# Modulated transformer block with chunked decayed delta-rule attention and an MLP

A Trainium2 kernel in raw Bass, and a series of changes to it. Each change is traced through the code, then its result is given.

A setup block computes the modulation rows, broadcasts them over the partitions with selector matmuls, builds the decay tables and starts to turn the weight slots into `w_hi`. `main` then handles two batches of 128 tokens per step; the MLP of one step is interleaved with the attention of the next, and the compute engines walk the same list `mixed`. In the first step no MLP runs yet, so its places in the list are used for the remaining weight slots: `act` makes `w_hi` with `high_part`, `dve` compares with `differs`, and `sp` refills the four `wst` buffers. A flag from these comparisons chooses between a program that uses `w_hi` and a general one that streams the full weights. Inside a block the order between engines comes from explicit semaphores; most of those in `main` count per step.

## The inputs

The reference program's inputs, by name, type and shape:

~~~text
L0_attn_out: float32 [4, 2048, 256]
L0_attn_Ww: float32 [256, 256]
L0_attn_Wr: float32 [256, 256]
L0_attn_decay: float32 [4]
L0_attn_log_alpha: float32 [4]
L0_ffn_w1_w: float32 [1024, 256]
L0_ffn_w1_s: float32 [1024]
L0_ffn_w2_w: float32 [1024, 256]
L0_ffn_w2_s: float32 [1024]
L0_ffn_h1_w: float32 [1024, 1024]
L0_ffn_h1_s: float32 [1024]
L0_ffn_h2_w: float32 [1024, 1024]
L0_ffn_h2_s: float32 [1024]
L0_ffn_w3_w: float32 [256, 1024]
L0_ffn_w3_s: float32 [256]
L0_c: float32 [4, 256]
L0_wmod: float32 [256, 1536]
~~~

## The kernel

This version passes the check below. Parts that the changes do not touch are left out, as marked.

~~~python
from contextlib import ExitStack
import numpy as np
import concourse.bass as bass
from concourse import mybir
F32 = mybir.dt.float32
F32R = mybir.dt.float32r
I32 = mybir.dt.int32
ACT = mybir.ActivationFunctionType
ALU = mybir.AluOpType
AX = mybir.AxisListType
P = 128
B, T, D = 4, 2048, 256
H, DH, C = 4, 64, 64
HID = 1024
KT = D // P
HK = HID // P
NB = 2
NG = B // NB
NP = NB * (H // 2)
STEPS = (T // P) * NG
TOK = NB * P
LEVELS = 6
HB = C // 2
EPS = 1e-5
# ... lines 25 to 28 left out
BLOCKS = BLK_W3 + HK * KT
SLOT = 8
SLOTS = BLOCKS // SLOT
STAGES = 4
EARLY = 3 * STAGES
CO_ID, CO_EYE = 0, P
CO_MASK = CO_EYE + HB
CO_UP = CO_MASK + LEVELS * C
CO_DIST = CO_UP + C
CO_TURN = CO_DIST + 1
CO_ROW = CO_TURN + P
CO_BLK = CO_ROW + P
CO_E = CO_BLK + 2
CO_N = CO_E + 1
# ... lines 43 to 62 left out
def selectors():
    return np.repeat(np.eye(B, dtype=np.float32), P, axis=1)
def half(k):
    return slice(C * k, C * k + C)
def adaln_block(nc, x, wts, wv, wr, wmod, cT, scales, s3, decay, const, sel, out):
    pow_dram = nc.dram_tensor("decay_powers", (H, P), F32, kind="Internal").ap()
    with ExitStack() as ctx:
        def sb(name, shape, dt=F32, c=ctx):
            return c.enter_context(nc.sbuf_tensor(name, [P] + list(shape), dt))
        def sem(name):
            return ctx.enter_context(nc.semaphore(name))
        def sems(name, n):
            return [sem(f"{name}{i}") for i in range(n)]
        duo = [ctx.enter_context(nc.psum_tensor(f"duo{i}", [P, 2, 512], F32)) for i in range(2)]
        solo = [ctx.enter_context(nc.psum_tensor(f"solo{i}", [P, 512], F32)) for i in range(2)]
        mlp = [ctx.enter_context(nc.psum_tensor(f"mlp{i}", [P, 512], F32)) for i in range(2)]
# ... lines 79 to 101 left out
        act_lo = [sb(f"act_lo{i}", [HK, TOK], F32R) for i in range(2)]
        slot_diff = sb("slot_diff", [SLOTS])
        any_diff = sb("any_diff", [1])
        row_diff = sb("row_diff", [1])
        x_in = sem("x_in")
        decay_in, const_in, c_in, small_in, wst_in = sem("decay_in"), sem("const_in"), sem("c_in"), sem("small_in"), sems("wst_in", STAGES)
        hi_done, diff_done, row_done, gate_done, spread = sem("hi_done"), sem("diff_done"), sem("row_done"), sem("gate_done"), sems("spread", 2)
        exp_ready, gamma_mid, gamma_ready, pow_ready = sem("exp_ready"), sem("gamma_mid"), sem("gamma_ready"), sem("pow_ready")
        pow_turned, pow_row, pow_out, pow_in, pow_full = sem("pow_turned"), sem("pow_row"), sem("pow_out"), sem("pow_in"), sem("pow_full")
# ... lines 111 to 113 left out
        def load_slot(sp, u):
            if u >= STAGES:
                sp.wait_ge(diff_done, u - STAGES + 1)
            sp.dma_start(wst[u % STAGES][:], wts[u]).then_inc(wst_in[u % STAGES], 16)
        def high_part(act, u):
            act.wait_ge(wst_in[u % STAGES], 16 * (u // STAGES + 1))
            act.copy(w_hi[:, SLOT * u:SLOT * (u + 1), :], wst[u % STAGES][:].rearrange("p (b n) -> p b n", n=P)).then_inc(hi_done, 1)
        def differs(dve, u):
            dve.wait_ge(hi_done, u + 1)
            if u > 0:
                dve.wait_ge(diff_done, u)
            dve.scalar_tensor_tensor(diff[:], wst[u % STAGES][:], 1.0,
                                     w_hi[:, SLOT * u:SLOT * (u + 1), :].bitcast(F32).rearrange("p b n -> p (b n)"),
                                     ALU.mult, ALU.not_equal, accum_out=slot_diff[:, u:u + 1]).then_inc(diff_done, 1)
        with ExitStack() as tmp:
            wmod_sb = sb("wmod_sb", [KT, 6 * D], F32, tmp)
            cT_sb = sb("cT_sb", [KT, B], F32, tmp)
            scT = sb("scT", [KT, B], F32, tmp)
            s3_sb = sb("s3_sb", [D], F32, tmp)
            sel_sb = sb("sel_sb", [B, P], F32, tmp)
            row = sb("row", [4, D], F32, tmp)
            sgn = sb("sgn", [2, D], F32, tmp)
            mag = sb("mag", [2, D], F32, tmp)
            NPAIR = H // 2
            dec = sb("dec", [NPAIR + H + NPAIR], F32, tmp)
            gam = sb("gam", [NPAIR + H + NPAIR], F32, tmp)
            edec = sb("edec", [NPAIR + H + NPAIR], F32, tmp)
            powers = sb("powers", [H], F32, tmp)
            pow_row_sb = sb("pow_row_sb", [P], F32, tmp)
            hank = sb("hank", [H, C], F32, tmp)
            DEC_PAIR, DEC_ALL, DEC_ALPHA = slice(0, NPAIR), slice(NPAIR, NPAIR + H), slice(NPAIR + H, NPAIR + H + NPAIR)
            with nc.Block() as block:
                @block.sync
                def _(sp):
                    sp.dma_start(dec[:], decay).then_inc(decay_in, 16)
                    sp.dma_start(con[:], const).then_inc(const_in, 16)
                    sp.dma_start(xin[:], x[0:NB, 0:P, :].rearrange("b p d -> p b d")).then_inc(x_in, 16)
                    sp.dma_start(wst[0][:], wts[0]).then_inc(wst_in[0], 16)
                    sp.wait_ge(pow_row, 1)
                    sp.dma_start(pow_dram, pow_row_sb[0:H, :]).then_inc(pow_out, 16)
# ... lines 154 to 158 left out
                    for s in range(2, STAGES):
                        sp.dma_start(wst[s][:], wts[s]).then_inc(wst_in[s], 16)
                    for u in range(STAGES, EARLY + STAGES):
                        load_slot(sp, u)
                @block.scalar
                def _(act):
                    for dst, src in ((cT_sb[:], cT), (wmod_sb[:], wmod)):
                        act.dma_start(dst, src).then_inc(c_in, 16)
                    for dst, src in ((s3_sb[0:B], s3), (sel_sb[0:B], sel.rearrange("b (a p) -> b a p", p=P)), (scale_sb[:], scales),
                                     (wv_sb[:], wv), (wr_sb[:], wr)):
                        act.dma_start(dst, src).then_inc(small_in, 16)
# ... lines 170 to 173 left out
                    for b in range(B):
                        act.wait_ge(mod_spread, b + 1)
                        act.copy(mods[:, b, 0:2, :], duo[b % 2][:, 0, :].rearrange("p (k d) -> p k d", k=2)).then_inc(spread[0], 1)
                        for u in range(STAGES + 2 * b, STAGES + 2 * b + 2):
                            high_part(act, u)
# ... lines 179 to 195 left out
                def _(dve):
# ... lines 197 to 216 left out
                    def modulation():
                        lo_bank, mid_bank, hi_bank = duo[0][0:B, 0, :], duo[0][0:B, 1, :], duo[1][0:B, 0, :]
                        dve.wait_ge(mod_full, 1)
                        dve.tensor_copy(row[0:B, 0, :], lo_bank[:, 0:D])
                        dve.tensor_scalar(row[0:B, 1, :], lo_bank[:, D:2 * D], 1.0, None, ALU.add)
                        dve.tensor_copy(row[0:B, 2, :], mid_bank[:, 0:D])
                        dve.tensor_copy(row[0:B, 3, :], hi_bank[:, D:2 * D]).then_inc(row_done, 1)
                        g = row[0:B, 2:4, :]
                        dve.wait_ge(row_done, 1)
                        dve.tensor_scalar(sgn[0:B], g, 0.0, 2.0, ALU.is_ge, ALU.mult)
                        dve.scalar_tensor_tensor(mag[0:B], g, -1.0, g, ALU.mult, ALU.max).then_inc(gate_done, 1)
                        dve.wait_ge(gate_done, 1)
                        dve.tensor_scalar(sgn[0:B], sgn[0:B], -1.0, None, ALU.add)
                        dve.tensor_scalar(mag[0:B], mag[0:B], 0.25, None, ALU.max).then_inc(gate_done, 1)
                        dve.wait_ge(gate_done, 2)
                        dve.tensor_tensor(g, mag[0:B], sgn[0:B], ALU.mult).then_inc(gate_done, 1)
                        dve.wait_ge(gate_done, 3)
                        dve.wait_ge(small_in, 5 * 16)
                        dve.tensor_tensor(row[0:B, 3, :], row[0:B, 3, :], s3_sb[0:B, :], ALU.mult).then_inc(gate_done, 1)
                        dve.wait_ge(col_full, 1)
                        for k in range(KT):
                            dve.tensor_copy(sbm[:, k, :], mlp[0][:, B * k:B * k + B])
                            dve.tensor_scalar(cb1[:, k, :], mlp[0][:, B * (KT + k):B * (KT + k + 1)], 1.0, None, ALU.add)
                    for u in range(2):
                        differs(dve, u)
                    modulation()
                    for u in range(2, STAGES):
                        differs(dve, u)
                    tables()
                    for b in range(B):
                        dve.wait_ge(mod_spread, b + 1)
                        dve.tensor_copy(mods[:, b, 2:4, :], duo[b % 2][:, 1, :].rearrange("p (k d) -> p k d", k=2)).then_inc(spread[1], 1)
                        for u in range(STAGES + 2 * b, STAGES + 2 * b + 2):
                            differs(dve, u)
                    for h in range(NPAIR):
                        dve.tensor_scalar(wr_sb[:, h, :], wr_sb[:, h, :], gam[:, NPAIR + H + h:NPAIR + H + h + 1], None, ALU.mult)
                @block.tensor
                def _(pe):
                    pe.wait_ge(pow_ready, 1)
                    pe.transpose(solo[1][0:H, 0:P], powers[:], con[:, CO_ID:CO_ID + P]).then_inc(pow_turned, 1)
                    pe.wait_ge(silu_done, 1)
                    for i, bank in enumerate((duo[0][0:B, 0, :], duo[0][0:B, 1, :], duo[1][0:B, 0, :])):
                        for k in range(KT):
                            mm = pe.matmul(bank, scT[:, k, :], wmod_sb[:, k, 2 * D * i:2 * D * (i + 1)], start=k == 0, stop=k == KT - 1)
                    mm.then_inc(mod_full, 1)
                    for q in range(2 * KT):
                        for k in range(KT):
                            mm = pe.matmul(mlp[0][:, B * q:B * q + B], wmod_sb[:, k, 3 * D + q * P:3 * D + (q + 1) * P],
                                           scT[:, k, :], start=k == 0, stop=k == KT - 1)
                    mm.then_inc(col_full, 1)
                    pe.wait_ge(pow_in, 32)
                    flat = hank[:].rearrange("p h n -> p (h n)")
                    pe.matmul(solo[0][:, 0:H * C], con[:, CO_TURN:CO_TURN + P], flat, start=True, stop=True).then_inc(pow_full, 1)
                    pe.matmul(solo[1][:, 0:H * C], con[:, CO_ROW:CO_ROW + P], flat, start=True, stop=True).then_inc(pow_full, 1)
                    pe.wait_ge(gate_done, 4)
                    for b in range(B):
                        if b >= 2:
                            for i in range(2):
                                pe.wait_ge(spread[i], b - 1)
                        for i in range(2):
                            mm = pe.matmul(duo[b % 2][:, i, :], sel_sb[0:B, b, :], row[0:B, 2 * i:2 * i + 2, :].rearrange("p k d -> p (k d)"),
                                           start=True, stop=True)
                        mm.then_inc(mod_spread, 1)
        main(nc, ctx, sb, sem, sems, locals())
def main(nc, ctx, sb, sem, sems, env):
    (x, wts, out, duo, solo, mlp, w_hi, wv_sb, wr_sb, con, scale_sb, ca1, sa, ga, gbs, cb1, sbm, level_mask, intra_mask,
     head_decay, tail_decay, chunk_decay, minus_half, flag_i, state, rT, xin, act_hi, act_lo, slot_diff, any_diff, row_diff) = (env[k] for k in (
        "x", "wts", "out", "duo", "solo", "mlp", "w_hi", "wv_sb", "wr_sb", "con", "scale_sb", "ca1", "sa", "ga", "gbs", "cb1", "sbm",
        "level_mask", "intra_mask", "head_decay", "tail_decay", "chunk_decay", "minus_half", "flag_i", "state", "rT",
        "xin", "act_hi", "act_lo", "slot_diff", "any_diff", "row_diff"))
    x_in, const_in, diff_done, flag_col, flag_row, flag_max, flag_set, load_slot, high_part, differs = (env[k] for k in (
        "x_in", "const_in", "diff_done", "flag_col", "flag_row", "flag_max", "flag_set", "load_slot", "high_part", "differs"))
    ident = con[:, CO_ID:CO_ID + P]
    st1 = sb("st1", [NB, 6])
    mv1 = sb("mv1", [NB, 2])
    ve1 = sb("ve1", [NB])
    rstd1 = sb("rstd1", [NB])
    h = sb("h", [NB, D])
    r = sb("r", [NB, D])
    ss = sb("ss", [NB * H])
    ssm = sb("ssm", [NB * H])
    rinv = sb("rinv", [NB * H])
    gah = sb("gah", [NB, D])
    base = sb("base", [NB, D])
    hT = sb("hT", [KT, NB, P])
    v = sb("v", [NB, D])
    kg = sb("kg", [NP, 2, DH])
    gram = sb("gram", [2, NP, C])
    intra = sb("intra", [2, NP, C])
    rg = sb("rg", [NP, P])
    lv = [sb(f"lv{i}", [2, NP, C]) for i in range(2)]
    near = sb("near", [2 * NP, C])
    inv = sb("inv", [2 * NP, HB])
    inv_t = sb("inv_t", [2 * NP, HB])
    invT = sb("invT", [2, NP, C])
    mi = sb("mi", [2 * NP, HB])
    vn = sb("vn", [NP, 2, DH])
    o_state = sb("o_state", [NP, P])
    oT = sb("oT", [NP, P])
    x1 = [sb(f"x1_{i}", [NB, D]) for i in range(2)]
    st2 = sb("st2", [NB, 6])
    mv2 = sb("mv2", [NB, 2])
    ve2 = sb("ve2", [NB])
    rstd2 = sb("rstd2", [NB])
    xn2 = sb("xn2", [NB, D])
    h2 = sb("h2", [KT, NB, P])
    xh = sb("xh", [KT, TOK], F32R)
    xl = sb("xl", [KT, TOK], F32R)
    gate = [sb(f"gate{i}", [TOK]) for i in range(2)]
    full = [sb(f"full{i}", [TOK]) for i in range(2)]
    y = sb("y", [NB, D])
    w_full = sb("w_full", [SLOT, P])
    ln1_stats, ln1_mv, ln1_ve, ln1_rstd = sem("ln1_stats"), sem("ln1_mv"), sem("ln1_ve"), sem("ln1_rstd")
    h_mid, h_ready, sq_ready, ss_ready = sem("h_mid"), sem("h_ready"), sem("sq_ready"), sem("ss_ready")
    ss_floor, rinv_ready, r_ready, gah_ready, base_ready = (sem(k) for k in (
        "ss_floor", "rinv_ready", "r_ready", "gah_ready", "base_ready"))
    hT_full, hT_ready, rT_full, rT_carry, rT_ready = (sem(k) for k in ("hT_full", "hT_ready", "rT_full", "rT_carry", "rT_ready"))
    v_full, v_ready, kg_full, kg_ready = sem("v_full"), sem("v_ready"), sem("kg_full"), sem("kg_ready")
    gram_full, gram_ready, intra_ready, rg_ready = (sem(k) for k in ("gram_full", "gram_ready", "intra_ready", "rg_ready"))
    near_ready = sem("near_ready")
    inv_sum, inv_ready, inv_t_ready, invT_ready = sem("inv_sum"), sems("inv_ready", LEVELS), sems("inv_t_ready", LEVELS), sem("invT_ready")
    lv_ready, mi_full, mi_ready, upd_full = (sems(k, LEVELS) for k in ("lv_ready", "mi_full", "mi_ready", "upd_full"))
    pred_full, u_ready, vn_full, vn_ready, ds_full, state_ready = (sems(k, 2) for k in (
        "pred_full", "u_ready", "vn_full", "vn_ready", "ds_full", "state_ready"))
    o_state_ready, oT_ready, ao_full, ao_scaled, x1_ready = sem("o_state_ready"), sem("oT_ready"), sem("ao_full"), sem("ao_scaled"), sem("x1_ready")
    ln2_stats, ln2_mv, ln2_ve, ln2_rstd, xn2_ready = (sem(k) for k in (
        "ln2_stats", "ln2_mv", "ln2_ve", "ln2_rstd", "xn2_ready"))
    h2T_full, h2_ready, xh_ready, xl_ready = sem("h2T_full"), sem("h2_ready"), sem("xh_ready"), sem("xl_ready")
    l_full, l_act, l_ready = sems("l_full", 3), sems("l_act", 3), sems("l_ready", 3)
    prod_ready, l1_hi = sem("prod_ready"), sem("l1_hi")
    y_full, y_mid, y_ready = sems("y_full", NB), sems("y_mid", NB), sem("y_ready")
    y_out = sem("y_out")
    w_in = sem("w_in")
    y_half = sems("y_half", NB)
    layers = [(name, m) for name in ("l1", "l2", "l3") for m in range(HK)]
    chain = [(name, k) for k in range(1, LEVELS) for name in ("mi", "upd")]
    chain += [(name, c) for c in range(2) for name in ("pred", "new", "state")] + [("attn_out", 0)]
    mixed = [("start", 0), ("y", 0), ("ln2", 0), ("y", 1), ("values", 0), ("gram", 0), ("keys", 0)]
    next_layer = iter(layers)
    for k, item in enumerate(chain):
        fill = 2 if k < HK // 2 else 0 if item == ("pred", 0) else 1
        mixed += [next(next_layer) for _ in range(fill)] + [item]
    mixed += list(next_layer) + [("norm2", 0)]
    def put_after(item, *new):
        at = mixed.index(item) + 1
        mixed[at:at] = new
    put_after(("l1", 1), ("turn", 0))
    put_after(("upd", 2), ("intra", 0))
    for k in range(1, LEVELS - 1):
        put_after(("upd", k), ("turn", k))
    next_norm = {("turn", 2): "stats", ("turn", 3): "norm", ("turn", 4): "unit"}
    def walk(part, now_on, pre=None, split=None):
        has_att, has_mlp, has_y, has_next = now_on
        for name, k in mixed:
            if name == "y":
                if has_y:
                    part(name, k)
            elif name in ("l1", "l2", "l3", "ln2"):
                slot = EARLY + layers.index((name, k)) if name != "ln2" else SLOTS
                if has_mlp:
                    part(name, k)
                elif has_att and split and slot < SLOTS:
                    split(slot)
            elif has_att:
                part(name, k)
            if has_next and pre and (name, k) in next_norm:
                pre(next_norm[name, k])
    ALL = (True, True, True, True)
    def first_step(step):
        step(0, 0, 0, (True, False, False, True))
    def run(eng, step):
        step(1, 1, 0, (True, True, False, True))
        step(2, 0, 1, ALL)
        with eng.Fori(2, STEPS // 2) as i:
            step(2 * i - 1, 1, i - 1, ALL)
            step(2 * i, 0, i, ALL)
        step(STEPS - 1, 1, STEPS // 2 - 1, (True, True, True, False))
        step(STEPS, 0, STEPS // 2, (False, True, True, False))
        step(STEPS + 1, 1, STEPS // 2, (False, False, True, False))
    def after(eng, semaphore, value):
        if not isinstance(value, int) or value > 0:
            eng.wait_ge(semaphore, value)
    def tokens(dram, g, t):
        rows = slice(t * P, (t + 1) * P) if isinstance(t, int) else bass.ds(t * P, P)
        return dram[g * NB:(g + 1) * NB, rows, :].rearrange("b p d -> p b d")
    def pairs(ap):
        return ap.rearrange("p (q n) -> p q n", q=NP)
    def grams(e):
        return duo[1][:, e, 0:NP * (C + 1)].rearrange("p (q n) -> p q n", n=C + 1)
    def nth(n, k):
        return HK * n - (HK - 1 - k)
    blocks = [(q, c, e) for q in range(NP) for c, e in ((0, 0), (1, 1), (0, 1), (1, 0))]
    quarters = [(e, q, c, i) for e in range(2) for q in range(NP) for c in range(2) for i in range(2)]
    def quarter(c, i):
        return slice(C * c + HB * i, C * c + HB * i + HB)
    def of_head(ap):
        return ap.rearrange("p (k n) -> p k n", n=HB)
    pair_of = [(b, hp) for b in range(NB) for hp in range(H // 2)]
    UNITS = 3 * HK + 2 * NB
    unit = {key: u for u, key in enumerate(layers)} | {("y", b): 3 * HK + 2 * b for b in range(NB)}
    def units_done(m, u):
        return UNITS * m - (UNITS - 1 - u)
    with nc.Block() as block:
        @block.sync
        def _(sp):
            def load(parts):
                for dst, blk, count in parts:
                    sp.dma_start(w_full[:, dst:dst + count, :],
                                 wts[blk // SLOT].rearrange("p (b n) -> p b n", n=P)[:, blk % SLOT:blk % SLOT + count, :]).then_inc(w_in, 32 // len(parts))
            def load_layers(m):
                for k in range(HK):
                    if k == 0:
                        after(sp, y_full[NB - 1], m - 1)
                    else:
                        sp.wait_ge(l_full[0], nth(m, k - 1))
                    load([(KT * i, w + KT * k, KT) for i, w in enumerate((BLK_W1, BLK_W2))])
                for i, w in ((1, BLK_H1), (2, BLK_H2)):
                    for k in range(HK):
                        if k == 0:
                            sp.wait_ge(l_full[i - 1], nth(m, HK - 1))
                        else:
                            sp.wait_ge(l_full[i], nth(m, k - 1))
                        load([(0, w + HK * k, HK)])
            def load_last(m):
                for k in range(NB):
                    if k == 0:
                        sp.wait_ge(l_full[2], nth(m, HK - 1))
                    else:
                        sp.wait_ge(y_full[k - 1], m)
                    load([(0, BLK_W3, SLOT)])
                    sp.wait_ge(y_half[k], m)
                    load([(0, BLK_W3 + SLOT, SLOT)])
            def program(general):
                run(sp, lambda *args: step(general, *args))
            def step(general, n, g, t, now_on):
                has_att, has_mlp, has_y, has_next = now_on
                if has_next:
                    sp.wait_ge(base_ready, n + 1)
                    sp.dma_start(xin[:], tokens(x, 1 - g, t + g)).then_inc(x_in, 16)
                if has_y:
                    if general:
                        load_last(n - 1)
                    sp.wait_ge(y_ready, n - 1)
                    sp.dma_start(tokens(out, g, t - 1), y[:]).then_inc(y_out, 16)
                if has_mlp and general:
                    load_layers(n)
            sp.wait_ge(base_ready, 1)
            sp.dma_start(xin[:], tokens(x, 1, 0)).then_inc(x_in, 16)
            for u in range(EARLY + STAGES, SLOTS):
                load_slot(sp, u)
            sp.wait_ge(flag_set, 1)
            any_low = sp.value_load(flag_i[0:1, 0:1], min_val=0, max_val=1)
            with sp.If(any_low > 0):
                program(True)
            with sp.Else():
                program(False)
            sp.wait_ge(y_out, 16 * STEPS)
        @block.gpsimd
        def _(pool):
            def rsqrt(dst, src, done):
                pool.tensor_tensor(dst[:], src[:], minus_half[:, 0:src.shape[1]], ALU.pow).then_inc(done, 1)
            def pre(name, nxt):
                if name == "stats":
                    pool.wait_ge(ln1_ve, nxt)
                    rsqrt(rstd1, ve1, ln1_rstd)
                if name == "norm":
                    pool.wait_ge(ss_floor, nxt)
                    rsqrt(rinv, ssm, rinv_ready)
            def residual(g, nxt, now):
                pool.wait_ge(h_ready, nxt)
                pool.tensor_tensor(gah[:], h[:], ga[:, g * NB:(g + 1) * NB, :], ALU.mult).then_inc(gah_ready, 1)
                pool.wait_ge(gah_ready, nxt)
                if now is not None:
                    pool.wait_ge(x1_ready, now)
                pool.tensor_tensor(base[:], xin[:], gah[:], ALU.add).then_inc(base_ready, 1)
            def step(n, g, t, now_on):
                now, has_next = n + 1, now_on[3]
                def part(name, k):
                    if name == "start":
                        pool.wait_ge(rT_ready, now)
                        pool.tensor_tensor(rg[:].rearrange("p (b q) n -> p b q n", b=NB),
                                           rT[g][:, :, 1:P + 1].rearrange("p (b q) n -> p b q n", b=NB),
                                           head_decay[:].rearrange("p q c n -> p q (c n)").unsqueeze(1).to_broadcast([P, NB, H // 2, P]),
                                           ALU.mult).then_inc(rg_ready, 1)
                    if name == "gram" or (name == "mi" and k < LEVELS - 1):
                        level = k + 1
                        if level == 1:
                            pool.wait_ge(gram_ready, now)
                        if level >= 3:
                            pool.wait_ge(mi_full[level - 2], now)
                        pool.tensor_tensor(lv[level % 2][:].rearrange("p e (b q) n -> p e b (q n)", b=NB),
                                           gram[:].rearrange("p e (b q) n -> p e b (q n)", b=NB),
                                           level_mask[:, level].rearrange("p e q n -> p e (q n)").unsqueeze(2).to_broadcast([P, 2, NB, P]),
                                           ALU.mult).then_inc(lv_ready[level], 1)
                    if name == "attn_out":
                        pool.wait_ge(ln2_ve, now)
                        rsqrt(rstd2, ve2, ln2_rstd)
                        if has_next:
                            residual(1 - g, n + 2, now)
                walk(part, now_on, lambda name: pre(name, n + 2))
            pre("stats", 1)
            pre("norm", 1)
# ... lines 519 to 522 left out
        def _(act):
            def step(n, g, t, now_on):
                now = n + 1
                def part(name, k):
                    if name == "start":
                        act.wait_ge(hT_full, now)
                        act.copy(hT[:].rearrange("p k b n -> p (k b n)"), duo[0][:, 0, :]).then_inc(hT_ready, 1)
                    if name == "values":
                        act.wait_ge(v_full, now)
                        act.copy(v[:].rearrange("p b n -> p (b n)"), solo[0][:]).then_inc(v_ready, 1)
                    if name == "gram":
                        act.wait_ge(gram_full, now)
                        for e in range(2):
                            ins = act.copy(gram[:, e], grams(e)[:, :, 0:C])
                        ins.then_inc(gram_ready, 1)
                    if name == "mi":
                        act.wait_ge(mi_full[k], now)
                        act.copy(mi[:].rearrange("p k n -> p (k n)"), duo[0][:, 0, 0:2 * NP * HB]).then_inc(mi_ready[k], 1)
                    if name == "turn" and k == LEVELS - 2:
                        act.wait_ge(inv_t_ready[k], now)
                        for i in range(2):
                            act.activation(invT[:].rearrange("p e q n -> p (e q) n")[:, :, HB * i:HB * (i + 1)], inv_t[:],
                                           ACT.Identity, scale=con[:, CO_BLK + i:CO_BLK + i + 1])
                    if name == "upd" and k == LEVELS - 1:
                        act.wait_ge(upd_full[k], now)
                        for c in range(2):
                            ins = act.activation(invT[quarter(c, 0)].rearrange("p e q n -> p (e q) n")[:, :, HB:C],
                                                 of_head(duo[0][quarter(c, 0), 1, 0:2 * NP * HB]), ACT.Copy, scale=-1.0)
                        ins.then_inc(invT_ready, 1)
                    if name == "new":
                        act.wait_ge(vn_full[k], now)
                        act.copy(vn[half(k)].rearrange("p q e n -> p (q e n)"), solo[1][half(k), :]).then_inc(vn_ready[k], 1)
                    if name == "state" and k == 1:
                        act.wait_ge(ds_full[1], now)
                        act.copy(o_state[:].rearrange("p q n -> p (q n)"), duo[0][:, 1, :]).then_inc(o_state_ready, 1)
                    if name == "ln2":
                        act.wait_ge(h2T_full, n)
                        for kt in range(KT):
                            for b in range(NB):
                                ins = act.activation(h2[:, kt, b, :], solo[1][:, (kt * NB + b) * P:(kt * NB + b + 1) * P], ACT.Identity,
                                                     bias=sbm[:, kt, (1 - g) * NB + b:(1 - g) * NB + b + 1],
                                                     scale=cb1[:, kt, (1 - g) * NB + b:(1 - g) * NB + b + 1])
                        ins.then_inc(h2_ready, 1)
                    if name == "l1":
                        act.wait_ge(l_full[0], nth(n, k))
                        if k >= 2:
                            act.wait_ge(prod_ready, nth(n, k - 2))
                        act.activation(gate[k % 2][:], mlp[k % 2][:, 0:TOK], ACT.Silu,
                                       scale=scale_sb[:, 0, k:k + 1]).then_inc(l_act[0], 1)
                        for j in ([k - 1] if k > 0 else []) + ([k] if k == HK - 1 else []):
                            act.wait_ge(prod_ready, nth(n, j))
                            act.copy(act_hi[0][:, j, :], full[j % 2][:]).then_inc(l1_hi, 1)
                    if name in ("l2", "l3"):
                        layer = 1 if name == "l2" else 2
                        act.wait_ge(l_full[layer], nth(n, k))
                        if k >= 2:
                            act.wait_ge(l_ready[layer], nth(n, k - 2))
                        else:
                            act.wait_ge(l_ready[layer - 1], nth(n, HK - 2 + k))
                        s = scale_sb[:, layer + 1, k:k + 1]
                        act.activation(full[k % 2][:], mlp[k % 2][:, 0:TOK], ACT.Gelu, scale=s)
                        act.activation(act_hi[layer % 2][:, k, :], mlp[k % 2][:, 0:TOK], ACT.Gelu, scale=s).then_inc(l_act[layer], 1)
                walk(part, now_on, split=lambda slot: high_part(act, slot))
            first_step(step)
            run(act, step)
        @block.vector
        def _(dve):
            def norm_stats(src, st, mv, ve, count, stats_done, mv_done, ve_done):
                for b in range(NB):
                    ins = dve.bn_stats(st[:, b, :], src[:, b, :])
                ins.then_inc(stats_done, 1)
                dve.wait_ge(const_in, 16)
                dve.wait_ge(stats_done, count)
                for b in range(NB):
                    ins = dve.bn_aggr(mv[:, b, :], st[:, b, :])
                ins.then_inc(mv_done, 1)
                dve.wait_ge(mv_done, count)
                dve.tensor_scalar(ve[:], mv[:, :, 1], EPS, None, ALU.add).then_inc(ve_done, 1)
# ... lines 601 to 624 left out
            def step(n, g, t, now_on):
                now = n + 1
                def low_part(layer, k):
                    dve.tensor_tensor(act_lo[layer % 2][:, k, :], full[k % 2][:], act_hi[layer % 2][:, k, :].bitcast(F32),
                                      ALU.subtract).then_inc(l_ready[layer], 1)
                def part(name, k):
                    if name == "start":
                        dve.wait_ge(rT_full, now)
                        dve.tensor_copy(rT[g][:, :, 0:1], rT[g][:, :, P:P + 1]).then_inc(rT_carry, 1)
                        dve.wait_ge(rT_carry, now)
                        dve.tensor_copy(rT[g][:, :, 1:P + 1], pairs(duo[0][:, 1, :])).then_inc(rT_ready, 1)
                    if name == "keys":
                        dve.wait_ge(kg_full, now)
# ... lines 638 to 640 left out
                    if name == "gram":
# ... lines 642 to 646 left out
                        dve.wait_ge(near_ready, now)
                        dve.tensor_tensor(inv[:], near[:, :, 0:HB], near[:, :, HB:C], ALU.add).then_inc(inv_sum, 1)
                        dve.wait_ge(inv_sum, now)
                        dve.tensor_tensor(inv[:], inv[:], con[:, CO_EYE:CO_EYE + HB].unsqueeze(1).to_broadcast([P, 2 * NP, HB]), ALU.add).then_inc(inv_ready[0], 1)
                    if name == "upd" and k < LEVELS - 1:
                        dve.wait_ge(upd_full[k], now)
                        dve.tensor_tensor(inv[:], inv[:], of_head(duo[0][:, 1, 0:2 * NP * HB]), ALU.subtract).then_inc(inv_ready[k], 1)
                    if name == "turn":
                        dve.wait_ge(inv_ready[k], now)
# ... lines 656 to 660 left out
                    if name == "pred":
# ... lines 662 to 664 left out
                        by_head = v[half(k)].rearrange("p b (q e d) -> p e (b q) d", e=2, d=DH)
                        dve.tensor_tensor(by_head, by_head, duo[1][half(k), :, 0:NP * DH].rearrange("p e (q d) -> p e q d", q=NP), ALU.subtract).then_inc(u_ready[k], 1)
                    if name == "state":
                        dve.wait_ge(ds_full[k], now)
# ... lines 669 to 673 left out
                        if k == 1:
                            dve.wait_ge(o_state_ready, now)
                            dve.tensor_tensor(oT[:].rearrange("p q n -> p (q n)"), o_state[:].rearrange("p q n -> p (q n)"),
                                              duo[0][:, 0, :], ALU.add).then_inc(oT_ready, 1)
                    if name == "attn_out":
                        xo = x1[g]
# ... lines 680 to 692 left out
                    if name == "ln2":
# ... lines 694 to 696 left out
                        dve.wait_ge(xh_ready, n)
                        dve.tensor_tensor(xl[:], flat, xh[:].bitcast(F32), ALU.subtract).then_inc(xl_ready, 1)
                    if name == "l1":
                        dve.wait_ge(l_act[0], nth(n, k))
# ... lines 701 to 724 left out
            first_step(step)
            dve.wait_ge(diff_done, SLOTS)
            dve.tensor_reduce(any_diff[:], slot_diff[:], AX.X, ALU.max).then_inc(flag_col, 1)
            dve.wait_ge(flag_row, 1)
# ... lines 729 to 733 left out
        def _(pe):
            def program(general):
                run(pe, lambda *args: step(general, *args))
            def step(general, n, g, t, now_on):
                now = n + 1
                def weights_in(m, u):
                    pe.wait_ge(w_in, 32 * units_done(m, u))
                def product(dst, w, parts, is_first, is_last):
                    for i, part in enumerate(parts):
                        general_ops = (w[1], part.bitcast(F32)) if general else (w[0], part)
                        mm = pe.matmul(dst, *general_ops, start=is_first and i == 0, stop=is_last and i == 1)
                    return mm
                def layer(name, k):
# ... lines 747 to 762 left out
                    if name in ("l2", "l3"):
# ... lines 764 to 766 left out
                        if k < 2:
                            pe.wait_ge(prod_ready if i == 1 else l_act[i - 1], nth(n, HK - 2 + k))
                        if k >= 2:
                            pe.wait_ge(l_act[i], nth(n, k - 2))
# ... lines 771 to 777 left out
                def last_layer(k):
# ... lines 779 to 796 left out
                    mm.then_inc(y_full[k], 1)
                def part(name, k):
                    if name in ("l1", "l2", "l3"):
                        layer(name, k)
# ... lines 801 to 830 left out
                    if name == "mi":
                        pe.wait_ge(const_in, 16)
                        pe.wait_ge(lv_ready[k], now)
                        pe.wait_ge(inv_ready[k - 1] if k < LEVELS - 1 else inv_t_ready[k - 1], now)
                        for e, q, c, i in quarters:
                            if k < LEVELS - 1:
# ... lines 837 to 913 left out
INPUTS = ("x", "wts", "wv", "wr", "wmod", "cT", "scales", "s3", "decay", "const", "sel")
def kernel(**inputs):
# ... lines 916 to 918 left out
    def turned(w):
        o, i = w.shape
        return w.reshape(o // P, P, i // P, P).transpose(3, 0, 2, 1).reshape(P, -1, P)
# ... lines 922 to 941 left out
    aps = [nc.dram_tensor(f"in_{k}", arrays[k].shape, F32, kind="ExternalInput").ap() for k in INPUTS]
    out = nc.dram_tensor("out_y", (B, T, D), F32, kind="ExternalOutput").ap()
# ... lines 944 to 947 left out
~~~

## The check

Each version is built for the chip and then run in the instruction-level simulator with its race detector on. The run must end, and the outputs must be finite and agree with the reference within bounds. A version can fail by a data race (a PSUM bank conflict among them), a semaphore race, a deadlock, NaN or inf, wrong values, a read of memory that it has not written, or a refusal by the build. The simulator fills memory that was never written with NaN and refuses most reads of bytes that still belong to an earlier tile.

## Change 1, to the kernel above

~~~diff
--- before.py
+++ after.py
@@ -372,11 +372,11 @@
                 if has_y:
                     part(name, k)
             elif name in ("l1", "l2", "l3", "ln2"):
-                slot = EARLY + layers.index((name, k)) if name != "ln2" else SLOTS
+                place = layers.index((name, k)) if name != "ln2" else 1
                 if has_mlp:
                     part(name, k)
-                elif has_att and split and slot < SLOTS:
-                    split(slot)
+                elif has_att and split and place % 2 == 0 and EARLY + place // 2 < SLOTS:
+                    split(EARLY + place // 2)
             elif has_att:
                 part(name, k)
             if has_next and pre and (name, k) in next_norm:
~~~

During the first step, `walk` now calls `split` at every second entry of `layers`, rather than at consecutive entries, to handle the weight slots from `EARLY` on. Two things are to be checked: whether every slot up to `SLOTS - 1` still gets one `high_part` and one `differs` before the wait for `diff_done` at `SLOTS`, and whether the `hi_done`, `diff_done` and `wst_in` waits stay free of a cycle with the attention parts.

The loaders name 16 blocks each for `BLK_W1`, `BLK_W2` and `BLK_W3` and 64 each for `BLK_H1` and `BLK_H2`. That is 176 blocks, so `SLOTS` is 22 and slots 12 to 21 remain for the first step. The even places 0 to 18 of the 24 `layers` give `EARLY + place // 2` = 12 to 21. Places 20 and 22 give 22 and 23, which fail `< SLOTS`, and `ln2` takes the odd place 1. Each slot is handled once, inside `first_step(step)`, so `diff_done` counts to 22.

Slots 12 to 15 are loaded in the setup block on `diff_done` 9 to 12, and `dve` compares slots 0 to 11 there. A later slot u needs `diff_done` at u - 3, the `differs` of slot u - 4, eight entries of `layers` earlier. `differs` needs `hi_done` at u + 1 from its own entry.

`act` and `dve` walk one `mixed`, so the attention parts between two splits have the same splits before them on `act` and `dve`. Every slot edge points to the same entry or an earlier one, and no circle closes.

Verdict: it passes the check.

Result: the version passed the check.

## Change 2, on top of change 1

~~~diff
--- before.py
+++ after.py
@@ -132,6 +132,9 @@
             s3_sb = sb("s3_sb", [D], F32, tmp)
             sel_sb = sb("sel_sb", [B, P], F32, tmp)
             row = sb("row", [4, D], F32, tmp)
+            row_hi = sb("row_hi", [4, D], F32R, tmp)
+            row_lo = sb("row_lo", [4, D], F32R, tmp)
+            sel_r = sb("sel_r", [B, P], F32R, tmp)
             sgn = sb("sgn", [2, D], F32, tmp)
             mag = sb("mag", [2, D], F32, tmp)
             NPAIR = H // 2
@@ -233,6 +236,11 @@
                         dve.wait_ge(gate_done, 3)
                         dve.wait_ge(small_in, 5 * 16)
                         dve.tensor_tensor(row[0:B, 3, :], row[0:B, 3, :], s3_sb[0:B, :], ALU.mult).then_inc(gate_done, 1)
+                        dve.tensor_copy(sel_r[0:B], sel_sb[0:B])
+                        dve.wait_ge(gate_done, 4)
+                        dve.tensor_copy(row_hi[0:B], row[0:B]).then_inc(gate_done, 1)
+                        dve.wait_ge(gate_done, 5)
+                        dve.tensor_tensor(row_lo[0:B], row[0:B], row_hi[0:B].bitcast(F32), ALU.subtract).then_inc(gate_done, 1)
                         dve.wait_ge(col_full, 1)
                         for k in range(KT):
                             dve.tensor_copy(sbm[:, k, :], mlp[0][:, B * k:B * k + B])
@@ -268,14 +276,15 @@
                     flat = hank[:].rearrange("p h n -> p (h n)")
                     pe.matmul(solo[0][:, 0:H * C], con[:, CO_TURN:CO_TURN + P], flat, start=True, stop=True).then_inc(pow_full, 1)
                     pe.matmul(solo[1][:, 0:H * C], con[:, CO_ROW:CO_ROW + P], flat, start=True, stop=True).then_inc(pow_full, 1)
-                    pe.wait_ge(gate_done, 4)
+                    pe.wait_ge(gate_done, 6)
                     for b in range(B):
                         if b >= 2:
                             for i in range(2):
                                 pe.wait_ge(spread[i], b - 1)
                         for i in range(2):
-                            mm = pe.matmul(duo[b % 2][:, i, :], sel_sb[0:B, b, :], row[0:B, 2 * i:2 * i + 2, :].rearrange("p k d -> p (k d)"),
-                                           start=True, stop=True)
+                            for part in (row_hi, row_lo):
+                                mm = pe.matmul(duo[b % 2][:, i, :], sel_r[0:B, b, :], part[0:B, 2 * i:2 * i + 2, :].rearrange("p k d -> p (k d)"),
+                                               start=part is row_hi, stop=part is row_lo)
                         mm.then_inc(mod_spread, 1)
         main(nc, ctx, sb, sem, sems, locals())
 def main(nc, ctx, sb, sem, sems, env):
~~~

The modulation rows are split into F32R parts `row_hi` and `row_lo`, and the broadcast through `sel_r` becomes two accumulating matmuls per bank. Two things are to be checked: whether `gate_done` at 6 implies that `sel_r`, `row_hi` and `row_lo` are all written before `pe` reads them, and whether the `start` and `stop` flags make each `duo` bank hold exactly the sum of both products.

`gate_done` gets six increments, all from `dve`: two on `mag`, one on `g`, one on `row[0:B, 3, :]`, then `row_hi` and `row_lo`. The copy into `sel_r` follows `dve.wait_ge(small_in, 5 * 16)`, the full count of the five transfers, `sel_sb` among them. `row_hi` waits for count 4, so `row` is complete, and `row_lo` waits for 5. `sel_r` has no increment, but the `row_hi` and `row_lo` instructions follow its copy in the `dve` stream, and `row_lo` gives count 6 only after waiting for `row_hi`. The Trainium skill's page "VectorE: DVE Perf Modes" reports, for a read on the same engine, that one intervening instruction already removes the stale data. Count 6 covers all three tensors.

`duo[b % 2][:, i, :]` is 512 floats, one bank. The loop over `part` is innermost, so `row_hi` with `start=True` and `row_lo` with `start=False` follow each other in that bank. The skill's page "PSUM" says a first matmul clears the written bits and overwrites, and the next adds.

The selectors are 0 and 1, so the bank holds `row_hi` plus `row_lo`. `mod_spread` hangs on the last of the four matmuls, and `spread[i]` at b - 1 guards reuse.

Verdict: it passes the check.

Result: the version passed the check.

## Change 3, on top of change 2

~~~diff
--- before.py
+++ after.py
@@ -276,7 +276,7 @@
                     flat = hank[:].rearrange("p h n -> p (h n)")
                     pe.matmul(solo[0][:, 0:H * C], con[:, CO_TURN:CO_TURN + P], flat, start=True, stop=True).then_inc(pow_full, 1)
                     pe.matmul(solo[1][:, 0:H * C], con[:, CO_ROW:CO_ROW + P], flat, start=True, stop=True).then_inc(pow_full, 1)
-                    pe.wait_ge(gate_done, 6)
+                    pe.wait_ge(gate_done, 4)
                     for b in range(B):
                         if b >= 2:
                             for i in range(2):
~~~

The wait of `pe` before the broadcast matmuls is set to `gate_done` at 4 instead of 6. Two things are to be checked: whether the `sel_r` copy, which has no increment of its own, is finished before the first broadcast matmul, and whether the writes of `row_hi` and `row_lo` are ordered before the `pe` reads of them.

The fourth increment of `gate_done` is attached to the multiply `dve.tensor_tensor(row[0:B, 3, :], row[0:B, 3, :], s3_sb[0:B, :], ALU.mult)`. The copy `dve.tensor_copy(sel_r[0:B], sel_sb[0:B])` is the next instruction in the `dve` stream and increments nothing. A wait at 4 tells `pe` that the multiply is done and says nothing about what follows it. The first broadcast matmul takes `sel_r[0:B, b, :]` as an operand directly behind that wait, so its read of `sel_r` is unordered with the copy. That is a data race.

The writes of `row_hi` and `row_lo` carry increments 5 and 6. `pe` waits for neither, so both reads are unordered as well, which is a second fault. `sel_r` is met first: its copy is the first write behind the fourth increment, while `row_hi` comes after it and behind its own `dve.wait_ge(gate_done, 4)`.

The wait for `spread[i]` does not help, because it is asked for only from b = 2 on. On a chip the matmul could take old bytes as its selector, so the harm is real.

Verdict: it fails with a data race.

Result: the version failed with a data race.

~~~text
RaceCondition: Single-core race (core 0)
READ(sel_r) without proper synchronization with prior op WRITE(sel_r) which is DVE instruction #16, but this READ is only synchronized with DVE instructions through #15.
Prior Instruction I-177 : DVE TensorCopy out=[dt.float32r@sel_r_set:[[512, 4], [1, 512]]] in=[dt.float32@sel_sb_set:[[512, 4], [1, 512]]] 
Current Instruction I-267 :  PE Matmult wait:S[gate_done]>=4 out=[dt.float32@duo0_set:[[1024, 128], [1, 512]]] in=[dt.float32r@row_hi_set:[[1024, 4], [1, 512]], dt.float32r@sel_r_set:[[512, 4], [1, 128]]] start_tensor_calc=True stop_tensor_calc=False tile_size=(32, 128) tile_position=(0, 0) 
~~~
